# A change to a kernel

A Trainium2 kernel in Tile for eight cores. Each change is traced through the code before it is run; then its result is given, and at the end why.

## The inputs

From the reference program:

~~~python
kernel_name = 'mk_vit_tower_postln_d1_tok_img256_r4_887709'
~~~

The reference program's inputs, by name, type and shape, before any split over the cores:

~~~text
x: bfloat16 [4, 64, 128, 64]
L0_tok_W: bfloat16 [64, 1152]
L0_attn_Wq: bfloat16 [64, 64]
L0_attn_bq: bfloat16 [64]
L0_attn_Wk: bfloat16 [64, 64]
L0_attn_bk: bfloat16 [64]
L0_attn_Wv: bfloat16 [64, 64]
L0_attn_bv: bfloat16 [64]
L0_ffn_Wq_pk: bfloat16 [64, 512]
L0_ffn_pk_keys: bfloat16 [2, 64, 8, 32]
L0_ffn_Wq: bfloat16 [64, 512]
L0_ffn_keys_table: bfloat16 [32768, 64]
L0_ffn_values_table: bfloat16 [32768, 64]
L0_ffn_Wo: bfloat16 [512, 64]
~~~

## The kernel

This version passes the check below.

~~~python
import numpy as np
import ml_dtypes
import concourse.bass as bass
from concourse import mybir
DT = mybir.dt
A = mybir.AluOpType
AF = mybir.ActivationFunctionType
AX = mybir.AxisListType
F32, F16, BF = DT.float32, DT.float16, DT.bfloat16
NEG = -1e30
EPS_SEL = 2.0 ** -10
CUT = 40.0
ALL = ("core_a", "core_b", "hbm")
RG = [list(range(8))]
def input_shard_spec():
    return {
        "x": (("core_a", "core_b"), None, None, None),
        "L0_ffn_pk_keys": (None, None, ALL, None),
        "L0_ffn_Wq": (None, ALL),
        "L0_ffn_keys_table": (ALL, None),
        "L0_ffn_values_table": (ALL, None),
        "L0_ffn_Wo": (ALL, None),
    }
def _consts():
    k = np.arange(9)[:, None]
    p = np.arange(16)[None]
    ang = 2 * np.pi * k * p / 16
    dft = np.concatenate([np.cos(ang), -np.sin(ang)]) / 4.0
    dft[np.abs(dft) < 1e-12] = 0.0
    i = np.arange(128)
    ident = np.eye(128, dtype=np.float32)
    m_qk = np.where(i[None, :] <= i[:, None], 0.0, NEG)
    m_kq = np.where(i[:, None] <= i[None, :], 0.0, NEG)
    sq = np.concatenate([ident, m_qk, m_kq], axis=1).astype(ml_dtypes.bfloat16)
    off = np.stack([np.full(128, NEG), np.zeros(128)]).astype(np.float32)
    return dft.astype(np.float16), sq, off
def kernel(tc, ins, outs):
    nc = tc.nc
    V, S, G, PE = nc.vector, nc.scalar, nc.gpsimd, nc.tensor
    dft_np, sq_np, off_np = _consts()
    dft_d = nc.inline_tensor(dft_np, name="c_dft")
    sq_d = nc.inline_tensor(sq_np, name="c_sq")
    off_d = nc.inline_tensor(off_np, name="c_off")
    pid = nc.partition_id()
    half = pid % 2
    from contextlib import ExitStack
    with ExitStack() as st:
        cp = st.enter_context(tc.tile_pool(name="const", bufs=1))
        wp = st.enter_context(tc.tile_pool(name="work", bufs=2))
        psx = st.enter_context(tc.tile_pool(name="psx", bufs=3, space=bass.MemoryType.PSUM))
        psm = st.enter_context(tc.tile_pool(name="psm", bufs=3, space=bass.MemoryType.PSUM))
        psk = st.enter_context(tc.tile_pool(name="psk", bufs=2, space=bass.MemoryType.PSUM))
        pso = psm
        def ptile(name):
            return psm.tile([128, 512], F32, name=name, tag="m")
        xf = cp.tile([128, 72, 64], BF, name="xf")
        wtok = cp.tile([18, 64, 2, 64], BF, name="wtok")
        dft = cp.tile([18, 16], F16, name="dft")
        x = ins["x"]
        nc.sync.dma_start(out=wtok[:, :, 0, :], in_=ins["L0_tok_W"].rearrange("d (q c) -> q d c", c=64))
        nc.scalar.dma_start(out=dft[:], in_=dft_d[:, :])
        nc.sync.dma_start(out=xf[0:64, :, :], in_=x[0, :, 0:72, :])
        nc.sync.dma_start(out=xf[64:128, 0:64, :], in_=x[0, :, 64:128, :])
        sq = cp.tile([128, 384], BF, name="sq")
        nc.scalar.dma_start(out=sq[:], in_=sq_d[:, :])
        ident, m_qk, m_kq = sq[:, 0:128], sq[:, 128:256], sq[:, 256:384]
        wqa = cp.tile([128, 64], BF, name="wqa")
        wka = cp.tile([128, 64], BF, name="wka")
        wva = cp.tile([128, 65], BF, name="wva")
        for t in (wqa, wka, wva):
            V.memset(t[:], 0.0)
        V.memset(wva[64:65, 64:65], 1.0)
        for t, w, b in ((wqa, "Wq", "bq"), (wka, "Wk", "bk"), (wva, "Wv", "bv")):
            nc.scalar.dma_start(out=t[0:64, 0:64], in_=ins["L0_attn_" + w][:, :])
        for t, w, b in ((wqa, "Wq", "bq"), (wka, "Wk", "bk"), (wva, "Wv", "bv")):
            nc.sync.dma_start(out=t[64:65, 0:64], in_=ins["L0_attn_" + b][:].unsqueeze(0))
        kin = cp.tile([128, 64], BF, name="kin")
        V.memset(kin[:], 0.0)
        for p in range(2):
            nc.sync.dma_start(out=kin[64 * p:64 * p + 64, 32 * p:32 * p + 32],
                              in_=ins["L0_ffn_pk_keys"][p, :, 0, :])
        offv = cp.tile([128, 1], F32, name="offv")
        nc.sync.dma_start(out=offv[:], in_=off_d[bass.ds(half, 1), :].rearrange("a p -> p a"))
        wx = cp.tile([64, 128], BF, name="wx")
        for p in range(2):
            nc.sync.dma_start(out=wx[:, p * 32:p * 32 + 32],
                              in_=ins["L0_ffn_Wq_pk"][:, bass.ds(pid * 32 + p * 256, 32)])
        nc.sync.dma_start(out=wx[:, 64:128], in_=ins["L0_ffn_Wq"][:, :])
        wo = cp.tile([128, 64], BF, name="wo")
        V.memset(wo[64:128, :], 0.0)
        nc.sync.dma_start(out=wo[0:64, :], in_=ins["L0_ffn_Wo"][:, :])
        tab = cp.tile([128, 32, 128], BF, name="tab")
        nc.sync.dma_start(out=tab[:, :, 0:64], in_=ins["L0_ffn_values_table"].rearrange("(c p) d -> p c d", p=128))
        nc.sync.dma_start(out=tab[:, :, 64:128], in_=ins["L0_ffn_keys_table"].rearrange("(c p) d -> p c d", p=128))
        wz = cp.tile([128, 512], BF, name="wz")
        V.memset(wz[:], 0.0)
        ones = cp.tile([128, 128], BF, name="ones")
        V.memset(ones[:], 1.0)
        act0 = cp.tile([128, 1], F32, name="act0")
        S.activation(act0[:], wz[:, 0:1], AF.Exp)
        ps_w = ptile("ps_w")
        for i in range(16):
            PE.matmul(ps_w[:], wz[:, 0:128], wz[:], start=True, stop=True)
        h0s = cp.tile([128, 1024], F16, name="h0s")
        V.memset(h0s[64:128, :], 1.0)
        q1 = cp.tile([128, 512], F16, name="q1")
        V.memset(q1[64:128, :], 0.0)
        k1 = cp.tile([128, 1024], F16, name="k1")
        V.memset(k1[64:128, :], 1.0)
        neghalf = cp.tile([128, 4], F32, name="neghalf")
        G.memset(neghalf[:], -0.5)
        kaug = cp.tile([128, 64, 64], BF, name="kaug")
        kaf = kaug[:].rearrange("q a b -> q (a b)")
        G.memset(kaf[64:128, :], 1.0)
        qg = [cp.tile([128, 512], F16, name=f"qg{i}") for i in range(3)]
        for t in qg:
            G.memset(t[64:128, :], 0.0)
        vt = [cp.tile([128, 512], BF, name=f"vt{i}") for i in range(2)]
        for t in vt:
            G.memset(t[64:128, :], 0.0)
        qa = cp.tile([128, 4096], F16, name="qa")
        kx = cp.tile([128, 4096], F16, name="kx")
        vwa = cp.tile([128, 32, 65], F16, name="vwa")
        kbd = cp.tile([128, 128], BF, name="kbd")
        G.memset(kbd[:], 0.0)
        G.memset(vwa[:, :, 64:65], 1.0)
        G.memset(qa[0:64, :], 0.0)
        G.memset(kx[0:64, :], 1.0)
        ps_ma = psx.tile([128, 32, 16], F32, name="ps_ma", tag="x")
        ps_mb = psx.tile([128, 32, 16], F32, name="ps_mb", tag="x")
        for g in range(4):
            gs = slice(g * 16, g * 16 + 16)
            V.tensor_copy(wtok[:, gs, 1, :], wtok[:, gs, 0, :])
            for d in range(g * 16, g * 16 + 16):
                PE.matmul((ps_ma if d < 32 else ps_mb)[:, d % 32, :], wtok[:, d, :, :].rearrange("q u c -> q (u c)"), dft[:],
                          start=True, stop=True)
        m16 = cp.tile([128, 16, 64], F16, name="m16")
        S.copy(m16[:, :, 0:32], ps_ma[:].rearrange("q d p -> q p d"))
        V.tensor_copy(m16[:, :, 32:64], ps_mb[:].rearrange("q d p -> q p d"))
        V.tensor_copy(xf[64:128, 64:72, :], xf[64:128, 63:64, :].broadcast_to([64, 8, 64]))
        xv = xf[:].rearrange("q (n p) v -> q n p v", p=8)
        ps_l, ps_u = ptile("ps_l"), ptile("ps_u")
        for p in range(16):
            n0, pp = (0, p) if p < 8 else (1, p - 8)
            for u, ps in ((0, ps_l), (1, ps_u)):
                PE.matmul(ps[0:64, :], m16[64 * u:64 * u + 64, p, :],
                          xv[64 * u:64 * u + 64, n0:n0 + 8, pp, :].rearrange("q n v -> q v n"),
                          start=(p == 0), stop=(p == 15))
        h0v = h0s[0:64, :].rearrange("q (h v n) -> q h v n", h=2, n=16)
        for hf in range(2):
            vs = bass.ds(half * 32, 32) if hf == 0 else bass.ds(32 - half * 32, 32)
            for u, ps in ((0, ps_l), (1, ps_u)):
                src = ps[0:64, :].rearrange("q (v n) -> q v n", n=8)[:, vs, :]
                dst = h0v[:, hf, :, 8 * u:8 * u + 8]
                V.tensor_copy(dst, src)
        ps = ptile("ps_kt")
        PE.matmul(ps[0:64, 0:128], kin[:], ident, start=True, stop=True)
        S.copy(kbd[0:64, :], ps[0:64, 0:128])
        G.tensor_copy(kaug[0:32, :, :], kbd[0:32, 0:64].unsqueeze(1).broadcast_to([32, 64, 64]))
        G.tensor_copy(kaug[32:64, :, :], kbd[32:64, 64:128].unsqueeze(2).broadcast_to([32, 64, 64]))
        ps = ptile("ps_q")
        PE.matmul(ps[0:64, :], wqa[:], h0s[:, 0:512], start=True, stop=True)
        S.mul(q1[0:64, :], ps[0:64, :], 0.125)
        for i in range(2):
            ps = psx.tile([128, 512], F32, name="ps_k", tag="x")
            PE.matmul(ps[0:64, :], wka[:], h0s[:, i * 512:i * 512 + 512], start=True, stop=True)
            (S.copy if i else V.tensor_copy)(k1[0:64, i * 512:i * 512 + 512], ps[0:64, :])
        v1 = cp.tile([128, 8, 65], F16, name="v1")
        h0t = cp.tile([128, 4, 64], F32, name="h0t")
        def layernorm(z, out_of, n):
            st6 = wp.tile([128, 4, 6], F32, name="st6", tag="st6")
            mv = wp.tile([128, 4, 2], F32, name="mv", tag="mv")
            rstd = wp.tile([128, 4], F32, name="rstd", tag="rstd")
            for i in range(n):
                V.bn_stats(st6[:, i, :], z[:, i, :])
            for i in range(n):
                V.bn_aggr(mv[:, i, :], st6[:, i, :])
            V.tensor_scalar(rstd[:, 0:n], mv[:, 0:n, 1], 1e-5, None, A.add)
            G.tensor_tensor(out=rstd[:, 0:n], in0=rstd[:, 0:n], in1=neghalf[:, 0:n], op=A.pow)
            yield
            for i in range(n):
                V.tensor_scalar(out_of(i), z[:, i, :], mv[:, i, 0:1], rstd[:, i:i + 1], A.subtract, A.mult)
        hall = [cp.tile([64, 8, 256], F16, name=f"hall{i}") for i in range(2)]
        def attn1(hq):
            c0, tiles = 256 * hq, (2 * hq, 2 * hq + 1)
            mx = cp.tile([128, 2, 2], F32, name=f"mx1{hq}")
            for k, i in enumerate(tiles):
                w = (i + 1) * 128
                ps = psx.tile([128, 512], F32, name="ps_s", tag="x")
                PE.matmul(ps[:, w - 128:w], ident, m_qk, start=True, stop=True)
                PE.matmul(ps[:, 0:w], q1[:, i * 128:i * 128 + 128], k1[:, 0:w], start=False, stop=True, skip_group_check=True)
                V.tensor_reduce(mx[:, k, 0:1], ps[:, 0:w], axis=AX.X, op=A.max)
                ps = psx.tile([128, 512], F32, name="ps_s", tag="x")
                PE.matmul(ps[:], q1[:, i * 128:i * 128 + 128], k1[:, 512:1024], start=True, stop=True)
                V.tensor_reduce(mx[:, k, 1:2], ps[:], axis=AX.X, op=A.max)
            yield
            mxo = cp.tile([128, 2], F32, name=f"mxo1{hq}")
            V.scalar_tensor_tensor(out=mxo[:], in0=mx[:, :, 1], scalar=offv[:, 0:1], in1=mx[:, :, 0], op0=A.add, op1=A.max)
            nmx = cp.tile([128, 2], BF, name=f"nmx1{hq}")
            V.tensor_scalar(nmx[:], mxo[:], -1.0, None, A.mult)
            ps = ptile("ps_row")
            for k in range(2):
                PE.matmul(ps[64:65, k * 128:k * 128 + 128], nmx[:, k:k + 1], ident, start=True, stop=True)
            S.copy(q1[64:65, c0:c0 + 256], ps[64:65, 0:256])
            yield
            groups = [(4, 5), (6, 7), (0, 1), (2, 3)][:3 + hq]
            probs = []
            for grp in groups:
                ps = ptile("ps_st")
                pt = wp.tile([128, 512], F16, name="pt", tag="pt", bufs=6)
                off = 0
                for kb in grp:
                    lo = max(kb * 128 - c0, 0) if kb < 4 else 0
                    diag = kb in tiles
                    n = 256 - lo
                    if diag:
                        PE.matmul(ps[:, off:off + 128], ident, m_kq, start=True, stop=True)
                    PE.matmul(ps[:, off:off + n], k1[:, kb * 128:kb * 128 + 128], q1[:, c0 + lo:c0 + 256],
                              start=not diag, stop=True, skip_group_check=True)
                    probs.append((kb, lo, off, pt))
                    off += n
                S.activation(pt[:, 0:off], ps[:, 0:off], AF.Exp, bias=(offv[:, 0:1] if grp[0] >= 4 else 0.0))
            yield
            po = pso.tile([128, 2, 65], F32, name="po1", tag="m")
            first = True
            for kb, lo, o, pt in probs:
                for k in range(lo // 128, 2):
                    PE.matmul(po[:, k, :], pt[:, o + k * 128 - lo:o + k * 128 - lo + 128], v1[:, kb, :],
                              start=first, stop=True, skip_group_check=True)
                    first = False
            yield
            rs = cp.tile([128, 2], F32, name=f"rs1{hq}")
            V.reciprocal(rs[:], po[:, :, 64])
            z1 = cp.tile([128, 2, 64], F32, name=f"z1{hq}")
            for k in range(2):
                V.scalar_tensor_tensor(out=z1[:, k, :], in0=po[:, k, 0:64], scalar=rs[:, k:k + 1], in1=h0t[:, tiles[k], :],
                                       op0=A.mult, op1=A.add)
            h16 = cp.tile([128, 2, 64], F16, name=f"h16{hq}")
            for _ in layernorm(z1[:], lambda k: h16[:, k, :], 2):
                pass
            yield
            ht = cp.tile([64, 256], F16, name=f"ht{hq}")
            ps = ptile("ps_ht")
            for k in range(2):
                PE.matmul(ps[0:64, k * 128:k * 128 + 128], h16[:, k, :], ident, start=True, stop=True)
            V.tensor_copy(ht[:], ps[0:64, 0:256])
            with tc.collective(replica_groups=RG, shared_outs=[hall[hq][:]], sems=1) as cc:
                (recv,) = cc.sems
                cc.remote_dma_broadcast_einops(hall[hq][:], ht[:], remote_sem=recv, repeat="R p f -> S p R f")
                cc.wait_inc(recv, 16, acquire=[hall[hq][:]])
            yield
        def values1():
            for g in range(2):
                ps = ptile("ps_v")
                pv = ps[:, 0:260].rearrange("q (a b) -> q a b", b=65)
                for i in range(4):
                    t = g * 4 + i
                    PE.matmul(pv[:, i, :], h0s[:, t * 128:t * 128 + 128], wva[:], start=True, stop=True)
                S.copy(v1[:, g * 4:g * 4 + 4, :], pv)
            ps = ptile("ps_h0t")
            ph = ps[:, 0:256].rearrange("q (a b) -> q a b", b=64)
            for i in range(4):
                PE.matmul(ph[:, i, :], h0s[0:64, i * 128:i * 128 + 128], ident[0:64, 0:64], start=True, stop=True)
            S.copy(h0t[:], ph)
        ET = mybir.EngineType
        a0, a1 = attn1(0), attn1(1)
        pe_order = ExitStack()
        pe_order.enter_context(tc.manual_schedule(engines={ET.PE}))
        next(a0)
        values1()
        next(a0)
        next(a0)
        next(a0)
        next(a0)
        next(a1)
        next(a0)
        next(a1)
        next(a1)
        wx_s = cp.tile([64, 128], BF, name="wx_s")
        V.tensor_copy(wx_s[:, 0:64], wx[:, 0:64])
        V.tensor_scalar(wx_s[:, 64:128], wx[:, 64:128], 0.125, None, A.mult)
        part = cp.tile([128, 4, 512], F16, name="part")
        hres = cp.tile([64, 4, 128], F16, name="hres")
        zbs, rzs = {}, {}
        crow = nc.dram_tensor("crow", [8, 8, 128], F16)
        mrow = nc.dram_tensor("mrow", [16, 4, 128], F16)
        zrow = nc.dram_tensor("zrow", [8, 4, 128], F32)
        def front(r, i0=0, n=4):
            qr = qg[r % 3]
            if i0 == 0:
                rzs[r] = wp.tile([128, 4], F32, name="rz", tag="rz", bufs=4)
            ca, cb = i0 * 128, (i0 + n) * 128
            ps = ptile("ps_qp")
            for c in range(ca, cb, 256):
                PE.matmul(ps[:, c:c + 256], wx_s[:], hall[c // 256][:, r, :], start=True, stop=True)
            yield
            S.copy(qr[0:64, ca:cb], ps[0:64, ca:cb])
            S.copy(qa[64:128, r * 512 + ca:r * 512 + cb], ps[64:128, ca:cb])
            yield
            ps = ptile("ps_s2")
            for i in range(n):
                c0 = (i0 + i) * 128
                PE.matmul(ps[:, i * 128:i * 128 + 128], qr[:, c0:c0 + 128], kbd[:], start=True, stop=True)
            yield
            sv = ps[:].rearrange("q (a b) -> q a b", b=128)
            if r > 0:
                ss = wp.tile([128, 4, 128], F32, name="ss", tag="ss")
                S.copy(ss[:], sv)
                sv = ss[:]
                yield
            t16 = wp.tile([128, 4, 2, 16], F32, name="t16", tag="t16")
            for i in range(n):
                src = [sv[:, i, p * 64:p * 64 + 64] for p in range(2)]
                s2 = [wp.tile([128, 64], F32, name="s2", tag="s2", bufs=8) for _ in range(2)]
                for p in range(2):
                    V.max(t16[:, i, p, 0:8], src[p])
                for p in range(2):
                    V.match_replace(s2[p][:], in_to_replace=t16[:, i, p, 0:8], in_values=src[p], imm_value=-3e38)
                for p in range(2):
                    V.max(t16[:, i, p, 8:16], s2[p][:])
                yield
            cand = wp.tile([128, 4, 60], F32, name="cand", tag="cand")
            off = 0
            for a0, a1, nb in ((0, 1, 16), (1, 4, 8), (4, 8, 3), (8, 16, 1)):
                na = a1 - a0
                V.tensor_tensor(out=cand[:, 0:n, off:off + na * nb].rearrange("q i (a b) -> q i a b", b=nb),
                                in0=t16[:, 0:n, 1, 0:nb].unsqueeze(2).broadcast_to([128, n, na, nb]),
                                in1=t16[:, 0:n, 0, a0:a1].unsqueeze(3).broadcast_to([128, n, na, nb]), op=A.add)
                off += na * nb
            yield
            f16_ = wp.tile([128, 4, 16], F32, name="f16_", tag="f16_")
            for i in range(0, n, 2):
                c2 = [wp.tile([128, 60], F32, name="c2", tag="c2", bufs=4) for _ in range(2)]
                for k in range(2):
                    V.max(f16_[:, i + k, 0:8], cand[:, i + k, :])
                for k in range(2):
                    V.match_replace(c2[k][:], in_to_replace=f16_[:, i + k, 0:8], in_values=cand[:, i + k, :], imm_value=-3e38)
                for k in range(2):
                    V.max(f16_[:, i + k, 8:16], c2[k][:])
                yield
            cc_ = wp.tile([128, 4], F32, name="cc_", tag="cc_")
            chl = wp.tile([128, 2, 4], F16, name="chl", tag="chl")
            V.scalar_tensor_tensor(out=cc_[:, 0:n], in0=f16_[:, 0:n, 0], scalar=EPS_SEL - CUT, in1=f16_[:, 0:n, 15],
                                   op0=A.add, op1=A.max)
            V.tensor_scalar(cc_[:, 0:n], cc_[:, 0:n], -1.0, EPS_SEL, A.mult, A.add)
            V.tensor_copy(chl[:, 0, 0:n], cc_[:, 0:n])
            V.tensor_tensor(out=f16_[:, 0:n], in0=f16_[:, 0:n], in1=cc_[:, 0:n].unsqueeze(2).broadcast_to([128, n, 16]), op=A.add)
            V.tensor_tensor(out=chl[:, 1, 0:n], in0=cc_[:, 0:n], in1=chl[:, 0, 0:n], op=A.subtract)
            if r > 1:
                nc.sync.dma_start(out=crow[r].rearrange("a p -> p a"), in_=chl[:].rearrange("p h i -> p (h i)"))
                nc.sync.dma_start(out=qr[64:66, :], in_=crow[r].rearrange("(h i) p -> h (i p)", h=2))
            else:
                ps = ptile("ps_c")
                for i in range(n):
                    PE.matmul(ps[64:66, i * 128:i * 128 + 128], chl[:, :, i], ident, start=True, stop=True)
                yield
                S.copy(qr[64:66, i0 * 128:(i0 + n) * 128], ps[64:66, 0:n * 128])
            yield
            ez = wp.tile([128, 4, 16], BF, name="ez", tag="ez")
            S.activation(ez[:, 0:n], f16_[:, 0:n], AF.Exp)
            yield
            rz = rzs[r]
            V.tensor_reduce(rz[:, i0:i0 + n], ez[:, 0:n], axis=AX.X, op=A.add)
            V.reciprocal(rz[:, i0:i0 + n], rz[:, i0:i0 + n])
            nc.sync.dma_start(out=zrow[r, i0:i0 + n, :].rearrange("a p -> p a"), in_=rz[:, i0:i0 + n])
            if i0 + n == 4:
                zb = wp.tile([128, 512], F32, name="zb", tag="zb", bufs=3)
                nc.sync.dma_start(out=zb[:], in_=zrow[r].rearrange("a p -> (a p)").unsqueeze(0).broadcast_to([128, 512]))
                zbs[r] = zb
            yield
        def values(r):
            ps = ptile("ps_vw")
            pw = ps[:, 0:256].rearrange("q (a b) -> q a b", b=64)
            for i in range(4):
                PE.matmul(pw[:, i, :], vt[r % 2][:, i * 128:i * 128 + 128], wo[:], start=True, stop=True)
            yield
            V.tensor_tensor(out=vwa[:, r * 4:r * 4 + 4, 0:64], in0=pw,
                            in1=rzs.pop(r)[:].unsqueeze(2).broadcast_to([128, 4, 64]), op=A.mult)
            yield
        oas = {}
        def attn(r, kr):
            diag = kr == r
            k0, q0 = kr * 512, r * 512
            mx = wp.tile([128, 4], F32, name="mx", tag="mx")
            pend = []
            for i in range(4):
                q = qa[:, q0 + i * 128:q0 + i * 128 + 128]
                w = (i + 1) * 128 if diag else 512
                ps = ptile("ps_s")
                if diag:
                    PE.matmul(ps[:, w - 128:w], ident, m_qk, start=True, stop=True)
                PE.matmul(ps[:, 0:w], q, kx[:, k0:k0 + w], start=not diag, stop=True, skip_group_check=True)
                if pend:
                    V.tensor_reduce(*pend.pop(), axis=AX.X, op=A.max)
                pend.append((mx[:, i:i + 1], ps[:, 0:w]))
                yield
            V.tensor_reduce(*pend.pop(), axis=AX.X, op=A.max)
            nmx = wp.tile([128, 4], F16, name="nmx", tag="nmx")
            merge = diag and r % 2 == 1
            if merge:
                V.tensor_scalar(nmx[:], mx[:], -1.0, 0.0, A.mult, A.min)
            else:
                V.tensor_scalar(nmx[:], mx[:], -1.0, None, A.mult)
            yield
            p0 = 32 if diag else 0
            if r == 7 and diag:
                ps = ptile("ps_row")
                for i in range(4):
                    PE.matmul(ps[p0:p0 + 1, i * 128:i * 128 + 128], nmx[:, i:i + 1], ident, start=True, stop=True)
                yield
                S.copy(qa[p0:p0 + 1, q0:q0 + 512], ps[p0:p0 + 1, :])
            else:
                m = mrow[r + 8 * diag]
                nc.sync.dma_start(out=m.rearrange("a p -> p a"), in_=nmx[:])
                nc.sync.dma_start(out=qa[p0:p0 + 1, q0:q0 + 512], in_=m.rearrange("a p -> (a p)").unsqueeze(0))
                yield
            yield "gate"
            if merge:
                fa = wp.tile([128, 4], F32, name="fa", tag="fa")
                S.activation(fa[:], nmx[:], AF.Exp)
            po = pso.tile([128, 4, 65], F32, name="po", tag="m")
            def pv():
                kb, lo, pt = pend.pop(0)
                for i in range(lo // 128, 4):
                    PE.matmul(po[:, i, :], pt[:, i * 128:i * 128 + 128], vwa[:, kr * 4 + kb, :],
                              start=(kb == 0 and i == 0), stop=True, skip_group_check=True)
            for kb in range(4):
                lo = kb * 128 if diag else 0
                ps = ptile("ps_st")
                if diag:
                    PE.matmul(ps[:, lo:lo + 128], ident, m_kq, start=True, stop=True)
                PE.matmul(ps[:, lo:512], kx[:, k0 + kb * 128:k0 + kb * 128 + 128], qa[:, q0 + lo:q0 + 512],
                          start=not diag, stop=True, skip_group_check=True)
                if pend:
                    pv()
                pt = wp.tile([128, 512], F16, name="pt", tag="pt", bufs=6)
                S.activation(pt[:, lo:512], ps[:, lo:512], AF.Exp)
                pend.append((kb, lo, pt))
                yield "st"
            pv()
            if merge:
                oa = oas.pop(r)
                V.tensor_tensor(out=oa[:], in0=oa[:], in1=fa[:].unsqueeze(2).broadcast_to([128, 4, 65]), op=A.mult)
            yield "st"
            if not diag:
                oa = cp.tile([128, 4, 65], F32, name=f"oa{r}")
                V.tensor_copy(oa[:], po[:])
                oas[r] = oa
                yield
                return
            src = po
            if merge:
                src = wp.tile([128, 4, 65], F32, name="om", tag="om")
                V.tensor_tensor(out=src[:], in0=po[:], in1=oa[:], op=A.add)
            rs = wp.tile([128, 4], F32, name="rs", tag="rs")
            V.reciprocal(rs[:], src[:, :, 64])
            V.tensor_tensor(out=part[:, r // 2, (r % 2) * 256:(r % 2) * 256 + 256].rearrange("q (a b) -> q a b", b=64),
                            in0=src[:, :, 0:64], in1=rs[:].unsqueeze(2).broadcast_to([128, 4, 64]), op=A.mult)
            if r % 2:
                exchs.append(exchange(r // 2))
            yield
        def exchange(g):
            prc = wp.tile([128, 8, 64], F16, name="prc", tag="prc")
            with tc.collective(replica_groups=RG, shared_outs=[prc[:]], sems=1) as cc:
                (recv,) = cc.sems
                cc.remote_dma_broadcast_einops(prc[:], part[:, g, :].rearrange("p (s f) -> p s f", f=64),
                                               remote_sem=recv, rearrange="R p S f -> S p R f")
                cc.wait_inc(recv, 16, acquire=[prc[:]])
            for _ in range(5):
                yield
            ps = ptile("ps_y")
            PE.matmul(ps[:, 0:64], hres[:, g, :], ident[0:64, 0:64], start=True, stop=False)
            for h in range(8):
                PE.matmul(ps[:, 0:64], ident, prc[:, h, :], start=False, stop=(h == 7))
            yield
            y = wp.tile([128, 64], BF, name="y", tag="y")
            for _ in layernorm(ps[:, 0:64].unsqueeze(1), lambda i: y[:], 1):
                yield
                yield
                yield
            yall = wp.tile([128, 8, 64], BF, name="yall", tag="yall")
            with tc.collective(replica_groups=RG, shared_outs=[yall[:]], sems=1) as cc:
                (recv,) = cc.sems
                cc.remote_dma_broadcast_einops(yall[:], y[:], remote_sem=recv, repeat="R p f -> S p R f")
                cc.wait_inc(recv, 16, acquire=[yall[:]])
            nc.sync.dma_start(out=outs[0][g, :, :].rearrange("(t p) d -> p t d", p=128), in_=yall[:])
            yield
        units = [(0, h * 256, 256, list(range(4 * k, 4 * k + 4))) for h in range(2) for k in range(8)]
        units += [(r, 0, 512, [2 * k, 2 * k + 1]) for r in range(1, 8) for k in range(16)]
        NU = len(units)
        f0 = front(0, 0, 2)
        f1 = front(0, 2, 2)
        for _ in range(4):
            next(f0)
        next(a1)
        for _ in range(4):
            next(f0)
        next(a1)
        next(a1)
        for _ in f0:
            pass
        for _ in range(3):
            next(f1)
        pe_order.close()
        fronts, attns, exchs, ret = [], [], [], []
        kvs, left = {}, {r: 16 for r in range(8)}
        es, bs = {}, {}
        def is_pool(t):
            return (t % 2 == 0 or t % 32 == 7) and t < NU - 3
        def advance(queue):
            while queue:
                try:
                    return next(queue[0])
                except StopIteration:
                    queue.pop(0)
        ready = {}
        def advance_attn():
            advance(attns)
            for g in attns[1:2]:
                if ready.get(g) != "gate":
                    ready[g] = next(g, "gate")
        def xpart(t, h):
            r, lo, n, chunks = units[t]
            xs = psx.tile([128, 512], F32, name="xs", tag="x")
            cs = chunks[h * len(chunks) // 2:(h + 1) * len(chunks) // 2]
            for k, j in enumerate(cs):
                PE.matmul(xs[:, k * n:k * n + n], kaf[:, j * 128:j * 128 + 128], qg[r % 3][:, lo:lo + n],
                          start=True, stop=True)
            return xs
        def retrieve(t, w):
            r, lo, n, chunks = units[t]
            if r not in kvs:
                kvs[r] = psk.tile([128, 512], F32, name="kv", tag="kv")
            for k, j in enumerate(chunks):
                first, last = left[r] == 16 and k == 0, k == len(chunks) - 1 and left[r] == 1
                PE.matmul(kvs[r][:, lo:lo + n], tab[:, j, :], w[:, k * n:k * n + n], start=first, stop=last,
                          skip_group_check=True)
            left[r] -= 1
            if left[r] == 0:
                kv = kvs.pop(r)
                zb = zbs.pop(r)
                V.tensor_tensor(out=kx[64:128, r * 512:r * 512 + 512], in0=kv[64:128, :], in1=zb[64:128, :], op=A.mult)
                S.copy(vt[r % 2][0:64, :], kv[0:64, :])
                attns.append(values(r))
                if r < 7 and r % 2 == 0:
                    attns.append(attn(r + 1, r))
                attns.append(attn(r, r))
        with tc.manual_schedule(engines={ET.SP}):
            xn = [xpart(0, 0), xpart(0, 1)]
            for t in range(NU + 12):
                xc = xn
                if t < NU:
                    e = wp.tile([128, 1024], BF, name="e", tag="e", bufs=10)
                    es[t] = e
                if t + 1 < NU:
                    xn = [xpart(t + 1, 0)]
                if t < NU:
                    for h in range(2):
                        S.activation(e[:, h * 512:h * 512 + 512], xc[h][:], AF.Exp)
                if t + 1 < NU:
                    xn.append(xpart(t + 1, 1))
                for item in [i for i in ret if i[0] <= t]:
                    ret.remove(item)
                    retrieve(*item[1:])
                if t - 1 in es:
                    b = wp.tile([128, 1024], BF, name="b", tag="b", bufs=8)
                    V.tensor_scalar(b[:], es[t - 1][:], 1.0, None, A.is_ge)
                    bs[t - 1] = b
                for d in (1, 2):
                    if t - d in bs and is_pool(t - d) == (d == 1):
                        w = wp.tile([128, 1024], BF, name="w", tag="w", bufs=8)
                        (G if d == 1 else V).tensor_tensor(out=w[:], in0=bs.pop(t - d)[:], in1=es.pop(t - d)[:], op=A.mult)
                        u0 = (t - d) // 16 * 16
                        ret.append((max(t + (6 if d == 1 else 3), u0), t - d, w))
                if t == 40:
                    hcat = cp.tile([64, 2, 2048], F16, name="hcat")
                    for b in range(2):
                        V.tensor_copy(hcat[:, b, :], hall[b][:].rearrange("q r c -> q (r c)"))
                    tile_off = (pid // 4) * 256 + (pid % 4) // 2 * 2048 + (pid % 2) * 128
                    for g in range(4):
                        V.tensor_copy(hres[:, g, :], hcat[:].rearrange("q b c -> q (b c)")[:, bass.ds(tile_off + g * 512, 128)])
                if t == 0:
                    fronts.append(f1)
                    fronts.append(front(1))
                elif t % 16 == 10 and t // 16 + 2 < 8:
                    fronts.append(front(t // 16 + 2))
                advance(fronts)
                if t < 12:
                    advance(fronts)
                advance_attn()
                advance(exchs)
            while attns or exchs:
                advance(attns)
                advance(exchs)
~~~

## The check

Each version is built for the chip and then run in the instruction-level simulator with its race detector on. The run must end, and the outputs must be finite and agree with the reference within bounds. A version can fail by a data race, a semaphore race, a deadlock, NaN or inf, wrong values, a read of memory that it has not written, or a refusal by the build. The simulator fills memory that was never written with NaN and refuses most reads of bytes that still belong to an earlier tile. Tile gives a tile its slot at its first write; tiles of one tag take their slots in the order in which the code first writes them, while other ready work may be reordered; a deadlock over slots is found when the kernel is built.

## Change 1, to the kernel above

~~~diff
--- before.py
+++ after.py
@@ -499,8 +499,6 @@
         next(a1)
         for _ in f0:
             pass
-        for _ in range(3):
-            next(f1)
         pe_order.close()
         fronts, attns, exchs, ret = [], [], [], []
         kvs, left = {}, {r: 16 for r in range(8)}
@@ -545,10 +543,14 @@
                 if r < 7 and r % 2 == 0:
                     attns.append(attn(r + 1, r))
                 attns.append(attn(r, r))
-        with tc.manual_schedule(engines={ET.SP}):
+        with ExitStack() as sched:
+            sched.enter_context(tc.manual_schedule(engines={ET.SP, ET.PE}))
             xn = [xpart(0, 0), xpart(0, 1)]
             for t in range(NU + 12):
                 xc = xn
+                if t == 7:
+                    sched.close()
+                    sched.enter_context(tc.manual_schedule(engines={ET.SP}))
                 if t < NU:
                     e = wp.tile([128, 1024], BF, name="e", tag="e", bufs=10)
                     es[t] = e
@@ -579,13 +581,18 @@
                     tile_off = (pid // 4) * 256 + (pid % 4) // 2 * 2048 + (pid % 2) * 128
                     for g in range(4):
                         V.tensor_copy(hres[:, g, :], hcat[:].rearrange("q b c -> q (b c)")[:, bass.ds(tile_off + g * 512, 128)])
-                if t == 0:
+                if 2 <= t <= 6:
+                    fronts.append(f1)
+                    for _ in range((2, 2, 2, 2, 1)[t - 2]):
+                        advance(fronts)
+                    fronts.clear()
+                if t == 7:
                     fronts.append(f1)
                     fronts.append(front(1))
                 elif t % 16 == 10 and t // 16 + 2 < 8:
                     fronts.append(front(t // 16 + 2))
                 advance(fronts)
-                if t < 12:
+                if t < 15:
                     advance(fronts)
                 advance_attn()
                 advance(exchs)
~~~

### Trace

1. The diff, hunk by hunk.
   - Hunk 1 drops `for _ in range(3): next(f1)` from the block before the loop, so `f1 = front(0, 2, 2)` enters the loop unstarted. It touches `ps_qp` and `ps_s2` (tag "m"), `qg[0]` columns 256:512 and `qa` columns 256:512.
   - Hunk 2 replaces the SP-only `with` by an `ExitStack` named `sched`. It fixes the order on SP and PE for t = 0..6, then on SP only from t = 7.
   - Hunk 3 advances `f1` by (2, 2, 2, 2, 1) at t = 2..6. It queues `f1` and `front(1)` at t = 7 instead of t = 0, and keeps the doubled advance until t = 14 instead of t = 11.

2. Yields of `f1` (r = 0, i0 = 2, n = 2), counted by hand:
   - 1: after the `ps_qp` matmul.
   - 2: after the two `S.copy` into `qr[0:64, 256:512]` and `qa`.
   - 3: after `ps_s2`. `if r > 0` is false, so there is no `ss` yield.
   - 4 and 5: the two i trips.
   - 6: `cand`. 7: the single f16 trip of `range(0, 2, 2)`.
   - 8: after the `ps_c` matmuls. 9: after `S.copy(qr[64:66, 256:512], ...)`.
   - 10: `ez`. 11: `rz`, the `zrow` DMA, and `zb`, because i0 + n == 4.

   The new trips give t=2: 1, 2; t=3: 3, 4; t=4: 5, 6; t=5: 7, 8; t=6: 9. The general `advance(fronts)` calls find an empty list at t = 0..6, since `fronts` starts empty and at t = 2..6 `fronts.clear()` runs before them. `f1` is not exhausted at nine, so `advance` pops nothing.

3. Are columns 256:512 of `qg[0]` read before they are written? `units` gives units 0..7 lo = 0 and units 8..15 lo = 256. The first `xpart` to read columns 256:512 is `xpart(8, 0)`, traced at t = 7 by `xn = [xpart(t + 1, 0)]`. Row group 0:64 is written at t = 2 and rows 64:66 at t = 6. `xpart(7, *)`, traced at t = 6 ahead of step 9, reads only columns 0:256. The margin is one iteration, and it is enough because dependencies follow the traced order. With a sum of eight rather than nine, `xpart(8, 0)` would have seen rows 64:66 still zero, but the tuple sums to nine.

4. Does `f1` read a `hall[1]` that is already written? Its `ps_qp` reads `hall[c // 256]` with c = 256, so `hall[1]`. The `a1` calls are one before the last `next(a0)`, two after it, one after four `f0` steps, and two more: six in all. The sixth yield of `attn1` follows `cc.wait_inc(recv, 16, acquire=[hall[hq][:]])`. It still stands ahead of the loop, so that broadcast is traced first.

5. `front(1)`: is its `qg[1]` complete before unit 16? Its yields are 1 `ps_qp`, 2 copies, 3 `ps_s2`, 4 `ss`, 5 to 8 the i trips, 9 `cand`, 10 and 11 f16, 12 `ps_c`, 13 the copy into `qr[64:66]`, 14 `ez`, 15 `rz`.
   - t=7: `f1` takes 10 and 11.
   - t=8: the first `next` raises StopIteration, the queue pops, and `front(1)` takes 1; the second advance takes 2.
   - t=9: 3, 4. t=10: 5, 6. t=11: 7, 8. t=12: 9, 10. t=13: 11, 12. t=14: 13, 14.

   `xpart(16, 0)` is traced at t = 15, ahead of that trip's advance. Step 13 falls at t = 14, again one trip early. With the old bound `t < 12` it would have been late; `if t < 15` closes it.

6. Later fronts. `front(2)` joins at t = 10 (10 % 16 == 10), since t = 7 takes the other branch only. At t = 15 `front(1)` takes 15. At t = 16 it ends and `front(2)` takes 1. For r > 1 the `crow` route ends at yield 12, reached at t = 27; `xpart(32, 0)` is traced at t = 31. `front(2)` takes 14 at t = 29, `front(3)` runs t = 30..43 and reaches 12 at t = 41, before `xpart(48, 0)` at t = 47. `front(4)`, queued at 42, starts at 44 and reaches 12 at 55, before 63. `front(5)` starts at 58, so the delay is absorbed.

7. `qa`, `rzs` and `zbs`: are they in place when used? For r = 0, unit 15 (not pool) is multiplied at t = 17 and retrieved at t = 20. Unit 14 (pool) is multiplied at t = 15 and retrieved at t = 21, which brings `left[0]` to 0. There `zbs.pop(0)` needs `zb`, set at t = 7. `values(0)` pops `rzs[0]`, whose columns 2:4 were also written at t = 7. `attn(1, 0)`, queued at t = 21, reads `qa` columns 512:1024, written by `front(1)` step 2 at t = 8. `attn(3, 2)` is queued past t = 48, and `front(3)` step 2 falls at t = 31. All writers are traced before their readers.

8. Can the fixed PE order at t = 0..6 stall for ever? The PE order is `xpart(0,0)`, `(0,1)`, `(1,0)`, `(1,1)` and so on, with the `f1` matmuls and, at t = 6, `retrieve(1)` in between (unit 1: multiplied at t = 3, due at t = 6).
   - Tag "x" has three slots. `xpart(1, 1)` is the fourth tile and needs the slot of `xpart(0, 0)`, freed by the t = 0 `S.activation`, traced earlier and dependent on earlier PE work only.
   - Tag "m" sees `ps_qp`, `ps_s2` and `ps_c` in turn; `attns` and `exchs` are empty, so three slots suffice.
   - `ps_c` at t = 5 waits for the Vector chain from `ps_s2`. That chain needs earlier PE matmuls and the `S.copy` at t = 2, nothing behind it on PE.
   - e (10), b (8) and w (8) are not exhausted within seven trips.

   Every wait points backwards in traced order, so the order costs time and no cycle forms. `retrieve(1)` still precedes unit 0 (t = 7), so `left[r] == 16` gives `start` to the same matmul as before. The `kv` tile's write dependencies keep that order after PE is released. This matters because the Trainium skill's PSUM page says a starting matmul clears the written bits of the whole bank in the quadrants that it writes.

9. Does the shifted front meet attention and run out of "m" slots later? `front(3)` now opens `ps_qp` at t = 30 and `ps_s2` at t = 32, beside an attention holding `po`. `po` is the only tile whose release depends on further "m" tiles. `ps_qp`, `ps_s2`, `ps_s` and `ps_y` are emptied by copies or reductions that become ready without another "m" tile, and PE is no longer in a fixed order. Two slots keep turning over beside `po`, so this interleaving only queues.

10. SP order. No DMA is traced on SP in t = 0..6, so `sched.close()` followed by a new `enter_context` splits nothing that matters. The `zrow` write and the `zb` read of `f1` are both traced at t = 7, write first. `zb` has three slots, with its first tiles at t = 7, 15 and 29, while `zbs.pop(0)` comes at t = 21.

11. Legality and names. `ExitStack` is imported in the function, and closing then re-entering the stack is ordinary Python. No operand, shape or engine of any instruction changes, so the PSUM write rules and partition starts are as before. Copies into `qg[0]` columns 256:512 beside PE reads of columns 0:256 touch disjoint bytes of SBUF.

12. Weighing. No fault was found. The riskiest accesses are the reads of `qg[0]` by `xpart(8, 0)` and of `qg[1]` by `xpart(16, 0)`, each one trip after the last write. They are closed by `(2, 2, 2, 2, 1)[t - 2]` and `if t < 15`. A residual risk lies in how the builder treats reopening a manual order in mid-loop, which the printed lines do not show. The forecast is a pass.

Verdict before the run: it passes the check (chance of passing: 90 in 100).

### Result

The version passed the check.

## Why change 1 passed

A near version produced NaN or inf:

~~~text
concourse.bass_interp.WorkerFailure: Worker process crashed during simulation: 1 (exit code 1), 2 (exit code 1), 3 (exit code 1), 4 (exit code 1), 5 (exit code 1), 6 (exit code 1), 7 (exit code 1), 8 (exit code 1)
Worker 1 raised bass_rust.NonfiniteError: kx_198 has 16286 nonfinite elements, 24.8504638671875%
(The other workers' errors are in this exception's `raised`, and on stderr.)
~~~

From that version to this one:

~~~diff
--- before.py
+++ after.py
@@ -584,5 +584,5 @@
                 if 2 <= t <= 6:
                     fronts.append(f1)
-                    for _ in range((2, 2, 2, 1, 1)[t - 2]):
+                    for _ in range((2, 2, 2, 2, 1)[t - 2]):
                         advance(fronts)
                     fronts.clear()
~~~

The place most easily broken is unit 8, the first with lo = 256. `xpart(8, 0)` is traced at t = 7 by `xn = [xpart(t + 1, 0)]`, and `xpart(8, 1)` follows, both ahead of that trip's `advance(fronts)`. By then `f1` must have passed its ninth yield, which follows `S.copy(qr[64:66, i0 * 128:(i0 + n) * 128], ps[64:66, 0:n * 128])`. `(2, 2, 2, 2, 1)` sums to nine, so the copy is traced at t = 6. Tile orders overlapping accesses as they are traced, so a reader gets what the writes traced ahead of it leave.

The near version's tuple sums to eight. The copy then falls at t = 7, behind both `xpart(8, *)`, so unit 8 reads the zeros of `G.memset(t[64:128, :], 0.0)` where the negated threshold belongs. Its exponents lack that shift, and the products likely overflow on the way through `kv` into `kx`. The message names only `kx_198`, not the pair. Its 16286 elements fit the 64 × 256 = 16384 that columns 256:512 of rows 64:128 hold, the columns unit 8 feeds. Which instruction first overflowed is not shown.

Row groups of `front(1)` are kept in time by `if t < 15`; a smaller bound is not run.

The trace in hindsight. Step 3 decided it: it puts the last write at t = 6 and the read at t = 7, and says that with a sum of eight the rows would be "still zero", which is the near version's fault. Its yield counts recount correctly: nine for `f1` at t = 6, thirteen for `front(1)` at t = 14, before `xpart(16, 0)` at t = 15. Step 9 argues the "m" slots without a full count, and step 12 leaves open the reopened manual order; the pass settles both for the build and simulator. It is no proof of how the kernel runs on the chip.

To carry over. When a generator's steps are spread over loop trips, count its yields up to each write and compare that trip with the one in which a prefetched reader is traced, one ahead of its own unit here.
